# A change to a kernel

A Trainium2 kernel in raw Bass. Each change is traced through the code before it is run; then its result is given, and at the end why.

## The inputs

From the reference program:

~~~python
kernel_name = 'mk_adj_preln_d1_adj_r2_9495a3'
_drawn_inputs = setup_inputs
def setup_inputs(seed: int=0):
    np.random.seed(seed)
    _w = jnp.asarray
    def _rec_inputs():
        import jax
        import jax.numpy as jnp
        _gk = jax.random.key(seed)
        x = 7.22e-05 + 1 * jax.random.normal(jax.random.fold_in(_gk, 1), (8, 1024, 512), jnp.float32)
        _w = (1.0 + jnp.arange(1024, dtype=jnp.float32)) ** (-0.5)
        _w = _w / _w.mean()
        _pij = jnp.clip(0.00195312 * _w[:, None] * _w[None, :], 0.0, 1.0)
        _a = jax.random.uniform(jax.random.fold_in(_gk, 2), (8, 1024, 1024)) < _pij
        _a = jnp.logical_or(_a, jnp.eye(1024, dtype=bool))
        adj = _a.astype(jnp.int32)
        return (x, adj)
    x, adj = _rec_inputs()
    def _L0_gnn_setup():
        import jax, jax.numpy as jnp
        import numpy as np
        import math
        D_MODEL = 512
        N_HEADS = 16
        D_HEAD = D_MODEL // N_HEADS
        B, S = (4, 1024)
        key = jax.random.key(seed)
        ks = jax.random.split(key, 10)
        x = jax.random.normal(ks[0], (B, S, D_MODEL), dtype=jnp.float32)
        mask = jax.random.randint(ks[1], (B, S, S), 0, 2, dtype=jnp.int32)
        eye = jnp.eye(S, dtype=jnp.int32)[None]
        mask = jnp.maximum(mask, eye)
        std = 1.0 / math.sqrt(D_MODEL)
        Wq = jax.random.normal(ks[2], (D_MODEL, D_MODEL), dtype=jnp.float32) * std
        Wk = jax.random.normal(ks[3], (D_MODEL, D_MODEL), dtype=jnp.float32) * std
        Wv = jax.random.normal(ks[4], (D_MODEL, D_MODEL), dtype=jnp.float32) * std
        Wo = jax.random.normal(ks[5], (D_MODEL, D_MODEL), dtype=jnp.float32) * std
        bq = jnp.zeros((D_MODEL,), dtype=jnp.float32)
        bk = jnp.zeros((D_MODEL,), dtype=jnp.float32)
        bv = jnp.zeros((D_MODEL,), dtype=jnp.float32)
        bo = jnp.zeros((D_MODEL,), dtype=jnp.float32)
        return {'x': x, 'mask': mask, 'Wq': Wq, 'bq': bq, 'Wk': Wk, 'bk': bk, 'Wv': Wv, 'bv': bv, 'Wo': Wo, 'bo': bo}
    _L0_gnn_all = _L0_gnn_setup()
    _L0_gnn_in = {k: v for k, v in _L0_gnn_all.items() if k in ('Wq', 'bq', 'Wk', 'bk', 'Wv', 'bv', 'Wo', 'bo')}
    del _L0_gnn_all
    return {'x': x, 'adj': adj, 'L0_gnn_Wq': _L0_gnn_in['Wq'], 'L0_gnn_bq': _L0_gnn_in['bq'], 'L0_gnn_Wk': _L0_gnn_in['Wk'], 'L0_gnn_bk': _L0_gnn_in['bk'], 'L0_gnn_Wv': _L0_gnn_in['Wv'], 'L0_gnn_bv': _L0_gnn_in['bv'], 'L0_gnn_Wo': _L0_gnn_in['Wo'], 'L0_gnn_bo': _L0_gnn_in['bo']}
def setup_inputs(seed=0):
    import zlib
    import numpy as np
    out = dict(_drawn_inputs(seed))
    spreads = {'L0_gnn_bq': (0.0, 0.692),
     'L0_gnn_bk': (0.0, 0.8),
     'L0_gnn_bv': (0.0, 0.1),
     'L0_gnn_bo': (0.0, 0.1)}
    factors = {}
    for name, (base, spread) in spreads.items():
        noise = np.random.default_rng([zlib.crc32(name.encode()), seed]).standard_normal(out[name].shape)
        drawn = base * np.exp(spread * noise) if base else spread * noise
        out[name] = jnp.asarray(drawn.astype(out[name].dtype))
    for name, factor in factors.items():
        out[name] = (out[name] * factor).astype(out[name].dtype)
    return out
~~~

## The kernel

This version passes the check below. Parts that the changes do not touch are left out, as marked.

~~~python
import concourse.bass as bass
from concourse import mybir
from contextlib import ExitStack
B, S, D, H, P = 8, 1024, 512, 16, 128
DH = D // H
DC = D // P
QT = S // P
HG = P // DH
SCALE = float(DH) ** -0.5
EPS = 1e-5
MASKED = -1e30
F32 = mybir.dt.float32
# ... lines 13 to 15 left out
AX = mybir.AxisListType
def general_attention(nc, flag, x, adj, Wq, bq, Wk, bk, Wv, bv, Wo, bo, ident, out, scratch):
    qT_s, kT_s, v_s, o_s = scratch
    ctx = ExitStack()
    with ctx:
# ... lines 21 to 24 left out
        w = [sb(n, [P, DC, D]) for n in ("wq", "wk", "wv", "wo")]
        bqk = [sb(n, [P, DC]) for n in ("bq", "bk")]
        bv_row, bo_row = sb("bv_row", [P, D]), sb("bo_row", [P, D])
        idt = sb("ident", [P, P])
        x_in = sb("x_in", [P, D])
# ... lines 30 to 32 left out
        xn = sb("xn", [P, D])
        hT = sb("hT", [P, DC, P])
        qkT = [sb(n, [P, DC, P]) for n in ("qT", "kT")]
        v_out = sb("v_out", [P, D])
# ... lines 37 to 46 left out
        o_in, oT = sb("o_in", [P, D]), sb("oT", [P, DC, P])
        y, y_out = sb("y", [P, D]), sb("y_out", [P, D])
        ps = ctx.enter_context(nc.psum_tensor("g_ps", [P, 8, 512], F32))
        ps_t = ps[:, 0, :].rearrange("p (c n) -> p c n", c=DC)
        ps_q = [ps[:, 1 + j, :].rearrange("p (c n) -> p c n", c=DC) for j in range(2)]
# ... lines 52 to 81 left out
        def _(sp):
            def program():
                for n, wt in enumerate((Wq, Wk, Wv, Wo)):
                    sp.dma_start(w[n][:], wt.rearrange("(c p) n -> p c n", p=P)).then_inc(loaded, 16)
                for n, bias_ in enumerate((bq, bk)):
# ... lines 87 to 117 left out
        def _(dve):
            def program():
                nc.vector.memset(eps[:], EPS).then_inc(eps_set, 1)
                dve.wait_ge(loaded, WEIGHTS)
                with dve.Fori(0, TOKT) as i:
# ... lines 123 to 130 left out
                    for n in range(2):
                        for m in range(DC):
# ... lines 133 to 136 left out
                with dve.Fori(0, B) as b:
# ... lines 138 to 141 left out
                    with dve.Fori(0, H) as h:
                        for t in range(QT):
# ... lines 144 to 147 left out
                            nc.vector.reduce_max(rowmax[:], masked[:], AX.X).then_inc(max_ready, 1)
# ... lines 149 to 185 left out
        def _(pe):
            def program():
                pe.wait_ge(loaded, WEIGHTS)
                with pe.Fori(0, TOKT) as i:
                    pe.wait_ge(xn_ready, i + 1)
                    for c in range(DC):
# ... lines 192 to 194 left out
                    for n in range(2):
                        for m in range(DC):
                            for c in range(DC):
                                nc.tensor.matmul(ps_q[n][:, m, :], w[n][:, c, m * P:(m + 1) * P], hT[:, c, :], start=c == 0, stop=c == DC - 1)
                    for c in range(DC):
                        last = nc.tensor.matmul(ps_v, hT[:, c, :], w[2][:, c, :], start=c == 0, stop=c == DC - 1)
# ... lines 201 to 216 left out
                with pe.Fori(0, TOKT) as i:
                    pe.wait_ge(o_loaded, 32 * i + 32)
                    for c in range(DC):
# ... lines 220 to 222 left out
                    for c in range(DC):
                        last = nc.tensor.matmul(ps_y, oT[:, c, :], w[3][:, c, :], start=c == 0, stop=c == DC - 1)
# ... lines 225 to 229 left out
HALF = 512
UNITS = D // P
SWEEPS = S // HALF
PAIRS = HG // 2
TILES = SWEEPS * QT * PAIRS
SWEEP = QT * PAIRS
UP = 64.0
STACKED = 16 * 2 * P // DH
RING_KT = 4
X_SLOTS = 4
W_MAX = 120.0 / UP
LIM_W, LIM_B, LIM_N, LIM_QK = 0, 4, 5, 5 + 2 * HG
LIMITS = LIM_QK + HG
# ... lines 243 to 246 left out
NORMS = ("n", 0)
# ... lines 248 to 252 left out
SUMMED = {1: 0, 2: 2, 3: 4, 5: 6, 6: 8}
# ... lines 254 to 275 left out
    {("q", 0): 2, ("q", 1): 2, ("k", 0): 1, ("k", 1): 2, ("y", 0): 1, ("y", 1): 1, ("y", 2): 1, ("y", 3): 1, ("y", 4): 1, ("n", 0): 1},
    {("y", 5): 4, ("q", 0): 2, ("y", 6): 2, ("q", 1): 1, ("y", 7): 1, ("k", 0): 1, ("k", 1): 2, ("n", 0): 3},
    {("q", 0): 3, ("k", 0): 3, ("t", 0): 1, ("q", 1): 2, ("t", 1): 2, ("k", 1): 2, ("t", 2): 1, ("t", 3): 2, ("n", 0): 1, ("t", 4): 1},
    {("q", 0): 1, ("t", 5): 3, ("k", 0): 3, ("t", 6): 1, ("t", 7): 2, ("q", 1): 2, ("k", 1): 2, ("n", 0): 0},
]
STATS_AT = {(1, 15): 0, (1, 18): 1, (1, 21): 2, (1, 23): 3, (1, 26): 4, (1, 27): 5, (1, 28): 6, (1, 30): 7}
MEANS_AT, RSTD_AT, SHIFT_AT = (1, 31), (2, 1), (2, 5)
# ... lines 283 to 295 stand in the diff
LAST_BLOCKS = {6: ("p0", "p1"), 10: ("p2", "p3"), 14: ("p4", "p5", "dA", "d4", "d5"), 16: ("p6", "d6"), 17: ("p7", "d7")}
def terms_of(V):
    return LAST_TERMS if V >= LAST_SWEEP - 1 else TERMS
def blocks_of(V):
    return BLOCKS if V < LAST_SWEEP - 1 else UNIT_BLOCKS if V < LAST_SWEEP else LAST_BLOCKS
def terms_before(V):
    return sum(len(terms_of(W)) for W in range(V))
def sums_before(V):
    return SUMS * min(V, LAST_SWEEP - 1) + SUMMED_AT["A"] * max(0, V - LAST_SWEEP + 1)
def spread_out(chunk, slots):
    n = PIECES[chunk[2]]
    cuts = [n * i // len(slots) for i in range(len(slots) + 1)]
    return {at: (*chunk, a, z) for at, a, z in zip(slots, cuts, cuts[1:]) if a < z}
def chunk_plan():
    plan = {}
    for b in range(B):
        for up in range(UNITS):
            for (kind, t), (a, z) in PRODUCTS[up].items():
                if kind == "y" and b == 0 or b == B - 1 and (kind == "t" or up == UNITS - 1):
                    continue
                slots = [j for j in range(a, z + 1) if j % SWEEP not in BUSY] or [a]
                for at, run in spread_out((b, up, kind, t), [(b * UNITS + up) * TILES + j for j in slots]).items():
                    plan.setdefault(at, []).append(run)
    return plan
# ... lines 320 to 325 stand in the diff
        if c[2:] in lag[c[1]]:
            table.setdefault(ENDS[c] + lag[c[1]][c[2:]], []).append(c)
    return table
HIGH_AT, SQUARE_AT, LOW_AT = (after_products(lag) for lag in (HIGH_AFTER, SQUARE_AFTER, LOW_AFTER))
PRO_CHUNKS = [("t", n) for n in range(QT)] + [("q", 0), ("k", 0), ("q", 1), ("k", 1), ("v", 0), NORMS, ("v", 1)]
EARLY_BANK_OF = [4, 5, 6, 7, 0, 1, 2, 3, 4, 5, 6, 7, 4, 6, 5]
BANK_LEFT_BY = {("q", 0): ("t", 0), ("k", 0): ("t", 1), ("q", 1): ("t", 2), ("k", 1): ("t", 3), ("v", 0): ("q", 0), NORMS: ("q", 1), ("v", 1): ("k", 0)}
# ... lines 333 to 335 left out
LOWS_BEFORE = {c: n + 1 for n, c in enumerate(EARLY_LOWS)}
def count(kinds, chunks):
    return sum(c[0] in kinds for c in chunks)
def chunk_no(kinds, chunk):
    return count(kinds, PRO_CHUNKS) + sum(c[2] in kinds for c in SEQUENCE[:SEQUENCE.index(chunk)])
# ... lines 341 to 343 left out
def fast_attention(nc, x, adjT, Wq, bq, Wk, bk, Wv, bv, Wo, bo, ident, headones, out, parts, flag):
    ctx = ExitStack()
    with ctx:
# ... lines 347 to 350 left out
        w_hi = [sb(f"w{n}_hi", [P, DC, D], F16) for n in "qkvo"]
        w_lo = [sb(f"w{n}_lo", [P, DC, D], F16) for n in "qkvo"]
        WQ, WK, WV, WO = range(4)
        b_in = sb("b_in", [P, 3, DC])
        b_up = sb("b_up", [P, 3, DC])
        bo_row = sb("bo_row", [P, D])
# ... lines 357 to 362 left out
        limits = sb("limits", [P, LIMITS])
        largest = sb("largest", [P, 1])
        mask = sb("mask", [P, QT, S], BF16)
        edges = sb("edges", [P, EDGE_SLOTS, HALF], I32)
        hT_hi, hT_lo = sb("hT_hi", [P, DC, S], F16), sb("hT_lo", [P, DC, S], F16)
        oT_hi, oT_lo = sb("oT_hi", [P, DC, S], F16), sb("oT_lo", [P, DC, S], F16)
        x_in = sb("x_in", [P, X_SLOTS, D])
# ... lines 370 to 376 left out
        ring = sb("ring", [P, RING_KT * PAIRS, 2 * HALF])
        acc = sb("acc", [P, 2, PAIRS, 2 * HALF])
# ... lines 379 to 388 left out
        names = ("w_loaded_0 w_loaded_1 w_loaded_2 w_loaded_3 x_first_0 x_first_1 x_first_2 x_first_3 x_last q_high_stored k_high_stored q_low_stored k_low_stored w_hi_ready w_lo_ready const_ready ident_loaded biases_loaded const_loaded q_first_stored k_first_stored first_half_stacked second_half_stacked "
                 "stack_loaded chunk_ready high_ready low_ready v_ready norms_ready squared score_ready score_masked prob_ready "
                 "pv_done sum_done den_done ln_done rden_ready o_scaled o_hi_ready o_ready mask_ready x_stats x_mean ln_var rstd_ready shift_ready "
                 "x_normed x_biased y_ready part_added limits_ready limits_everywhere verdict_step")
# ... lines 393 to 396 left out
        edges_loaded = [sem(f"edges_loaded_{k}") for k in range(EDGE_SLOTS)]
# ... lines 398 to 400 left out
        out_t = out.rearrange("b (t p) d -> b t p d", p=P)
        adj_t = adjT.rearrange("b (t p) q -> b t p q", p=P)
        def at(b):
            return bass.ds(b, 1)
        def slot_of(kt, pair):
            return kt % RING_KT * PAIRS + pair
# ... lines 407 to 413 stand in the diff
        def x_last(t):
            return hT_hi[:].rearrange("p c s -> p (c s)").bitcast(F32)[:, t * D:(t + 1) * D] if t < QT // 2 else x_in[:, t % X_SLOTS, :]
        def unit_no(b, up):
            return b * UNITS + up
        def sweep_no(b, up, half):
            return (b * UNITS + up) * SWEEPS + half
# ... lines 420 to 425 left out
        def _(sp):
# ... lines 427 to 431 left out
            def load_stack(U, parity, kind, hl):
                sp.wait_ge(s[f"{kind}_{('high', 'low')[hl]}_stored"], 16 * U)
                for quarter, which in enumerate({"q": (0, 1, 0, 1), "k": (0, 0, 1, 1)}[kind]):
# ... lines 435 to 437 left out
            def load_edges(g, i):
                half, kt = divmod(i, QT)
                sp.dma_start(edges[:, i % EDGE_SLOTS, :], adj_t[at(g), kt, :, half * HALF:(half + 1) * HALF].rearrange("a p q -> p (a q)"))\
                    .then_inc(edges_loaded[i % EDGE_SLOTS], 16)
# ... lines 442 to 444 left out
            def load_first(kind, half):
                tokens = slice(half * HALF, (half + 1) * HALF)
                sp.wait_ge(s[kind + "_first_stored"], 16 * (half + 1))
                for quarter, hl in enumerate({"q": (0, 1, 0, 1), "k": (0, 0, 1, 1)}[kind]):
                    sp.dma_start(stack[kind][quarter * DH:(quarter + 1) * DH, 0, :, tokens],
                                 parts[kind][:, hl, tokens].rearrange("(h p) n -> p h n", h=HG))\
                        .then_inc(s[("first_half_stacked", "second_half_stacked")[half]], 16)
            def load_weights(n):
                sp.dma_start(staging(n), (Wq, Wk, Wv, Wo)[n].rearrange("(c p) n -> p c n", p=P)).then_inc(w_loaded[n], 16)
            for n in range(4):
                sp.dma_start(ring[:, (2, 3, 6, 7)[n], :].rearrange("p (c d) -> p c d", d=D), x_t[0, 2 * n:2 * n + 2].rearrange("t p d -> p t d"))\
# ... lines 456 to 458 left out
            load_edges(0, 0)
            load_weights(2)
            for i in range(1, EDGE_SLOTS):
                load_edges(0, i)
            for n, (half, kind) in enumerate(((0, "q"), (0, "k"), (1, "q"), (1, "k"))):
# ... lines 464 to 470 left out
                if n >= 2:
                    sp.wait_ge(s["mask_ready"], n - 1)
                    load_edges(0, n - 2 + EDGE_SLOTS)
            load_first("k", 1)
            load_weights(3)
            def graph(b, first, last):
                for up in range(UNITS):
                    U = unit_no(b, up)
                    for j in range(TILES):
                        G = U * TILES + j
                        for g, _, kind, t in [c for c in LOW_AT.get(G - 1, ()) if c[2] == "y"]:
                            sp.wait_ge(s["y_ready"], (g - 1) * QT + t + 1)
                            sp.dma_start(out_t[at(g - 1), t].rearrange("a p d -> p (a d)"), x_in[:, t % X_SLOTS, :])\
# ... lines 484 to 489 stand in the diff
                            if c[3] == 1:
                                sp.wait_ge(s["low_ready"], chunk_no(SPLIT, c) + 1)
                                store_part(c[2], 1)
                        for g, u, kind, t in [c for c in HIGH_AT.get(G - 3, ()) if c[2] in "qk"]:
                            if t == 1:
                                load_stack(unit_no(g, u) + 1, (u + 1) % 2, kind, 0)
                        for g, _, kind, t in [c for c in LOW_AT.get(G - 3, ()) if c[2] == "y"]:
                            sp.wait_ge(stored[t % X_SLOTS], 16 * ((g - 1) * (QT // X_SLOTS) + t // X_SLOTS + 1))
                            if t + X_SLOTS < QT:
                                load_x(g - 1, t + X_SLOTS)
                            else:
                                load_x(*((g, t) if last else (g + 1, t + X_SLOTS - QT)))
                        for g, u, kind, t in [c for c in LOW_AT.get(G - 3, ()) if c[2] in "qk"]:
# ... lines 503 to 516 stand in the diff
                                sp.dma_start(hT_hi[:].rearrange("p c s -> p (c s)").bitcast(F32).rearrange("p (c d) -> p c d", d=D),
                                             x_t[b, 0:QT // 2].rearrange("t p d -> p t d")).then_inc(s["x_last"], 16)
                            for t in range(2):
                                if LAST_Y["y", t][-1][0] == j - 2:
                                    sp.wait_ge(s["y_ready"], b * QT + t + 1)
                                    sp.dma_start(out_t[b, t], x_last(t)).then_inc(stored[t % X_SLOTS], 16)
                        if last:
# ... lines 524 to 534 left out
                        if up == UNITS - 1:
                            if j in (6, 8, 10, 12):
                                i = j // 2 - 3
                                sp.wait_ge(s["mask_ready"], (b + 1) * 2 * QT - EDGE_SLOTS + i + 1)
                                load_edges(b + 1, i)
                            for i, m in enumerate(MASK_AT[UNITS - 1]):
                                if m == j - 1:
                                    sp.wait_ge(s["mask_ready"], (b + 1) * 2 * QT + i + 1)
                                    load_edges(b + 1, i + EDGE_SLOTS)
# ... lines 544 to 553 left out
        def _(pe):
# ... lines 555 to 564 left out
            def chunk(b, up, kind, t, piece, to):
                U = unit_no(b, up)
                this = (b, up, kind, t)
                if piece == 0:
# ... lines 569 to 572 left out
                    if kind == "y":
                        pe.wait_ge(s["w_lo_ready"], 4)
# ... lines 575 to 587 left out
            def products(kind, t, hg, piece, to, bank, tile):
                cols = slice(hg * P, (hg + 1) * P)
                for m in range(piece, to):
                    if kind == "t":
                        i = nc.tensor.transpose(bank[:, m * P:(m + 1) * P], tile[:, m * P:(m + 1) * P], idt[:])
                    elif kind in "qk":
                        k, c = divmod(m, DC)
                        w, h = ((w_hi, hT_hi), (w_hi, hT_lo), (w_lo, hT_hi))[k]
                        i = nc.tensor.matmul(bank, w[WQ if kind == "q" else WK][:, c, cols], h[:, c, t * HALF:(t + 1) * HALF],
                                             start=m == 0, stop=m == 3 * DC - 1)
                    elif kind == "v":
                        tt, km = divmod(m, 3 * DC)
                        k, c = divmod(km, DC)
                        w, h = ((w_hi, hT_hi), (w_lo, hT_hi), (w_hi, hT_lo))[k]
                        tok = slice((t * QT // 2 + tt) * P, (t * QT // 2 + tt + 1) * P)
                        i = nc.tensor.matmul(bank[:, tt * P:(tt + 1) * P], h[:, c, tok], w[WV][:, c, cols], start=km == 0, stop=km == 3 * DC - 1)
# ... lines 604 to 606 left out
                    else:
                        k, c = divmod(m, DC)
                        w, o = ((w_hi, oT_hi), (w_lo, oT_hi), (w_hi, oT_lo))[k]
                        i = nc.tensor.matmul(bank, o[:, c, t * P:(t + 1) * P], w[WO][:, c, :], start=m == 0, stop=m == 3 * DC - 1)
                return i
            def scores(U, up, j):
                half, r = divmod(j, SWEEP)
                kt, pair = divmod(r, PAIRS)
                T = U * TILES + j
                if U == 0:
                    if j == 0:
                        pe.wait_ge(s["first_half_stacked"], 16 * 8)
                    if j == QT:
                        pe.wait_ge(s["second_half_stacked"], 16 * 8)
# ... lines 621 to 624 left out
                for hh in range(2):
                    h = 2 * pair + hh
                    i = nc.tensor.matmul(ps_s(j)[:, hh, :], stack["k"][:, up % 2, h, kt * P:(kt + 1) * P],
                                         stack["q"][:, up % 2, h, half * HALF:(half + 1) * HALF], start=True, stop=True)
                i.then_inc(s["score_ready"], 1)
            def weighted(U, up, half, kt, very_first):
                V = U * SWEEPS + half
                if kt == 0:
                    if half == 0:
                        pe.wait_ge(s["v_ready"], 2 * (U + 1))
                    if not very_first:
                        pe.wait_ge(s["o_scaled"], V)
                pe.wait_ge(s["prob_ready"], V * SWEEP + PAIRS * (kt + 1))
                for h in range(HG):
                    i = nc.tensor.matmul(ps[h * DH:(h + 1) * DH, BANK_O, :], v_sb[:, up % 2, kt, h * DH:(h + 1) * DH],
                                         head_of(ring[:, slot_of(kt, h // 2), :], h), start=kt == 0, stop=kt == QT - 1, tile_position=(0, h * DH))
                i.then_inc(s["pv_done"], 1)
            def last_y(what, t, a, z, bank):
                order = {"y": range(3 * DC), "part": [m for m in range(3 * DC) if m % DC < 2] + [m for m in range(3 * DC) if m % DC == 2], "rest": [m for m in range(3 * DC) if m % DC == DC - 1]}[what]
                for n in range(a, z):
                    k, c = divmod(order[n], DC)
                    w, o = ((w_hi, oT_hi), (w_lo, oT_hi), (w_hi, oT_lo))[k]
                    i = nc.tensor.matmul(bank, o[:, c, t * P:(t + 1) * P], w[WO][:, c, :], start=n == 0, stop=n == len(order) - 1)
                return i
            def last_y_run(n, what, t, piece, to):
                if piece == 0:
                    pe.wait_ge(s["o_ready"], B * UNITS if what == "y" else B * UNITS - 2)
                    if n < 2:
                        bank_free(SEQUENCE[n - 2])
                    elif n < 6:
                        pe.wait_ge(s["part_added"], n - 1)
                    else:
                        pe.wait_ge(s["y_ready"], (B - 1) * QT + n - 5)
                if what == "part" and to > 6:
                    pe.wait_ge(s["o_ready"], B * UNITS - 1)
                i = last_y(what, t, piece, to, ps[:, BANK_M + (len(SEQUENCE) + n) % 2, :])
                if to == (3 * DC if what == "y" else 3 * (DC - 1)):
                    i.then_inc(s["chunk_ready"], 1)
            def denominators(V, term, very_first):
                terms = terms_of(V)
                if term in "AB":
                    if term == "A" and not very_first:
                        pe.wait_ge(s["ln_done"], V)
                    pe.wait_ge(s["sum_done"], sums_before(V) + SUMMED_AT[term])
                for h in range(HG):
                    tile = acc[:, TERMS.index(term), h // 2, :] if term in "AB" else ring[:, slot_of(int(term), h // 2), :]
# ... lines 671 to 673 left out
            def blocks(U, up, half, r, very_first):
                for what, which in blocks_of(U * SWEEPS + half).get(r, ()):
                    if what == "p":
                        weighted(U, up, half, int(which), very_first)
                    else:
                        denominators(U * SWEEPS + half, which, very_first)
            def graph(b, first, last):
                for up in range(UNITS):
                    U = unit_no(b, up)
                    for j in range(TILES):
                        half, r = divmod(j, SWEEP)
                        if j + 1 < TILES:
                            scores(U, up, j + 1)
                        elif not (last and up == UNITS - 1):
                            scores(U + 1, up + 1, 0)
                        if half == 0 and not (first and up == 0):
                            blocks(U - 1, up + 1, 1, r + SWEEP, False)
                        if half == 1:
# ... lines 692 to 697 stand in the diff
                        if last and up == UNITS - 1:
                            for n, (what, t) in enumerate(LAST_Y):
                                for at, piece, to in LAST_Y[what, t]:
                                    if at == j:
                                        last_y_run(n, what, t, piece, to)
            def early(kind, t):
                m = PRO_CHUNKS.index((kind, t))
                bank = early_bank(m)
                if kind == "t":
                    pe.wait_ge(s["x_normed"], t + 1)
                else:
                    pe.wait_ge(s["low_ready"], LOWS_BEFORE[BANK_LEFT_BY[kind, t]])
                if kind == "n":
                    pe.wait_ge(s["squared"], 4)
                if kind in "qk":
                    pe.wait_ge(s["w_hi_ready"], "qk".index(kind) + 1)
                    pe.wait_ge(s["high_ready"], QT // 2 * (t + 1) + (2 if t else 0))
                    products(kind, t, 0, 0, DC, bank, None)
                    pe.wait_ge(s["low_ready"], LOWS_BEFORE["t", QT // 2 * (t + 1) - 1])
                    products(kind, t, 0, DC, 2 * DC, bank, None)
                    pe.wait_ge(s["w_lo_ready"], "qk".index(kind) + 1)
                    products(kind, t, 0, 2 * DC, 3 * DC, bank, None).then_inc(s["chunk_ready"], 1)
                else:
                    if kind == "v":
# ... lines 722 to 732 stand in the diff
            graph(B - 1, False, True)
# ... lines 734 to 739 stand in the diff
                last_y("rest", t, 0, 3, ps[:, t - QT // 2, :]).then_inc(s["chunk_ready"], 1)
        @block.scalar
        def _(act):
            def exp(U, j):
                half, r = divmod(j, SWEEP)
                act.wait_ge(s["score_masked"], U * TILES + j + 1)
                tile = ring[:, slot_of(*divmod(r, PAIRS)), :]
                nc.scalar.activation(tile, tile, ACT.Exp, scale=SCALE / UP / UP).then_inc(s["prob_ready"], 1)
            def high(bank, kind, t, up, hg, stored_before, spare):
# ... lines 749 to 752 left out
                elif kind in "qk":
# ... lines 754 to 756 left out
                    nc.scalar.activation(part[kind][:, 0, half], bank, ACT.Identity, bias=b_up[:, m, hg:hg + 1]).then_inc(s["high_ready"], 1)
# ... lines 758 to 773 left out
            def o_high(U, c, y_read):
# ... lines 775 to 777 left out
                nc.scalar.activation(oT_hi[:, c, :], o_raw[:], ACT.Identity, bias=b_up[:, 2, c:c + 1]).then_inc(s["o_hi_ready"], 1)
            def o_high_last(half):
                act.wait_ge(s["o_scaled"], SWEEPS * B * UNITS - 1 + half)
                tokens = slice(half * HALF, (half + 1) * HALF)
                nc.scalar.activation(oT_hi[:, UNITS - 1, tokens], o_raw[:, tokens], ACT.Identity, bias=b_up[:, 2, UNITS - 1:UNITS]).then_inc(s["o_hi_ready"], 1)
# ... lines 783 to 793 left out
            def to_mask(g, i):
                half, kt = divmod(i, QT)
                act.wait_ge(edges_loaded[i % EDGE_SLOTS], 16 * (g * (2 * QT // EDGE_SLOTS) + i // EDGE_SLOTS + 1))
                nc.scalar.activation(mask[:, kt, half * HALF:(half + 1) * HALF], edges[:, i % EDGE_SLOTS, :].bitcast(U32), ACT.Relu,
                                     bias=big[:], scale=-BIG).then_inc(s["mask_ready"], 1)
            def graph(b, first, last):
                for up in range(UNITS):
# ... lines 801 to 809 stand in the diff
                        if j == SWEEP + RECIPROCAL_AT:
                            reciprocal(U * SWEEPS)
                        if last and up == UNITS - 1 and j == SWEEP + SCALE_O_AT + 1:
                            o_high_last(0)
                        if j == O_HIGH_AT[up] and not (first and up == 0):
                            y_read = chunk_no(ALL, (b, 1, "y", QT - 1)) + 1 if up == 1 and not first else None
                            o_high(U - 1, (up - 1) % UNITS, y_read)
                        for c in HIGH_AT.get(U * TILES + j, ()):
                            g, u, kind, t = c
                            W = unit_no(g, u)
                            act.wait_ge(s["chunk_ready"], chunk_no(ALL, c) + 1)
                            high(chunk_bank(c), kind, t, u, (u + 1) % UNITS, 16 * W, 8 * SWEEPS * W if W else None)
                        for c in SQUARE_AT.get(U * TILES + j, ()):
# ... lines 823 to 831 stand in the diff
                            rstds(b + 1)
                        if (up, j) in NORMALISE_AT:
                            normalise(b, first, NORMALISE_AT[up, j])
                        if up == UNITS - 1:
                            for i, m in enumerate(MASK_AT[UNITS - 1]):
                                if m == j:
                                    to_mask(b + 1, i)
            nc.scalar.preload_act_table_set("natural_log_exp_and_others")
            def weights_high(n):
                act.wait_ge(w_loaded[n], 16)
                nc.scalar.activation(w_hi[n][:], staging(n), ACT.Copy, scale=UP).then_inc(s["w_hi_ready"], 1)
            def early_high(kind, t):
                m = PRO_CHUNKS.index((kind, t))
                act.wait_ge(s["chunk_ready"], m + 1)
                high(early_bank(m), kind, t, -1, 0, None, None)
            act.dma_start(idt[:], ident).then_inc(s["ident_loaded"], 16)
            for m, bias in enumerate((bq, bk, bv)):
                act.dma_start(b_in[:, m, :], bias).then_inc(s["biases_loaded"], 16)
            act.dma_start(head1[:], headones).then_inc(s["const_loaded"], 16)
            act.dma_start(bo_row[:], bo.partition_broadcast(P)).then_inc(s["const_loaded"], 16)
# ... lines 852 to 854 left out
            for t in range(QT // 2):
                early_high("t", t)
            weights_high(1)
            for t in range(QT // 2, QT):
                early_high("t", t)
            act.wait_ge(s["const_ready"], 5)
            early_high("q", 0)
            weights_high(2)
            early_high("k", 0)
            square(QT, "q", 0, None)
            square(QT + 1, "k", 0, None)
            early_high("q", 1)
# ... lines 867 to 873 stand in the diff
            graph(B - 1, False, True)
            U = B * UNITS - 1
            reciprocal(U * SWEEPS + 1)
            o_high_last(1)
        @block.vector
        def _(dve):
            def masked(U, j, very_first):
                half, r = divmod(j, SWEEP)
                kt, pair = divmod(r, PAIRS)
                V = U * SWEEPS + half
                before = (V - 1, kt + QT - RING_KT) if kt < RING_KT else (V, kt - RING_KT)
                if not (kt < RING_KT and very_first):
# ... lines 886 to 889 left out
                    else:
                        dve.wait_ge(s["sum_done"], sums_before(W) + SUMMED[k if k in SUMMED else k + 1] + pair + 1)
                dve.wait_ge(s["score_ready"], U * TILES + j + 1)
                nc.vector.tensor_tensor(ring[:, slot_of(kt, pair), :].rearrange("p (a n) -> p a n", n=HALF), ps_s(j),
                                        mask[:, kt:kt + 1, half * HALF:(half + 1) * HALF].to_broadcast([P, 2, HALF]), ALU.subtract)\
                    .then_inc(s["score_masked"], 1)
            def low(bank, ns, kind, t, hg, stored_before=None):
# ... lines 897 to 901 left out
                else:
# ... lines 903 to 905 left out
                    nc.vector.scalar_tensor_tensor(out=part[kind][:, 1, half], in0=bank, scalar=b_up[:, m, hg:hg + 1],
# ... lines 907 to 932 left out
            def scale_o(U, half):
                V = U * SWEEPS + half
# ... lines 935 to 938 left out
            def o_low(U, c):
                dve.wait_ge(s["o_hi_ready"], U + 1)
                nc.vector.scalar_tensor_tensor(out=oT_lo[:, c, :], in0=o_raw[:], scalar=b_up[:, 2, c:c + 1], in1=oT_hi[:, c, :],
                                               op0=ALU.add, op1=ALU.subtract).then_inc(s["o_ready"], 1)
            def o_low_last(half):
                dve.wait_ge(s["o_hi_ready"], B * UNITS + half)
                tokens = slice(half * HALF, (half + 1) * HALF)
                nc.vector.scalar_tensor_tensor(out=oT_lo[:, UNITS - 1, tokens], in0=o_raw[:, tokens], scalar=b_up[:, 2, UNITS - 1:UNITS],
                                               in1=oT_hi[:, UNITS - 1, tokens], op0=ALU.add, op1=ALU.subtract).then_inc(s["o_ready"], 1)
            def add_last(n, what, t):
                dve.wait_ge(s["chunk_ready"], len(PRO_CHUNKS) + len(SEQUENCE) + n + 1)
                if what == "rest":
                    dve.wait_ge(s["part_added"], t - QT // 2 + 1)
                else:
                    dve.wait_ge(s["x_biased"], (B - 1) * QT + 1 + list(LAST_BIAS_AT.values()).index(t))
                bank = ps[:, t - QT // 2, :] if what == "rest" else ps[:, BANK_M + (len(SEQUENCE) + n) % 2, :]
                i = nc.vector.scalar_tensor_tensor(out=x_last(t), in0=bank, scalar=1 / UP / UP, in1=x_last(t), op0=ALU.mult, op1=ALU.add)
                if what == "part":
                    i.then_inc(s["part_added"], 1)
                else:
                    i.then_inc(s["y_ready"], 1)
            def verdict(part):
                if part == 0:
                    dve.wait_ge(s["norms_ready"], B * UNITS)
                    nc.vector.tensor_reduce(limits[:, LIM_N:LIM_QK].rearrange("p (j h) -> p j h", j=2), norms[:].rearrange("p (j t h) -> p j h t", j=2, t=QT),
                                            AX.X, ALU.max).then_inc(s["limits_ready"], 1)
                elif part == 1:
                    dve.wait_ge(s["limits_everywhere"], 1)
                    nc.vector.scalar_tensor_tensor(out=limits[:, LIM_QK:LIMITS], in0=limits[:, LIM_N:LIM_N + HG], scalar=SCALE * SCALE,
                                                   in1=limits[:, LIM_N + HG:LIM_QK], op0=ALU.mult, op1=ALU.mult).then_inc(s["verdict_step"], 1)
                    nc.vector.tensor_scalar(limits[:, LIM_W:LIM_W + 4], limits[:, LIM_W:LIM_W + 4], BOUND_SQ / (W_MAX * UP), None, ALU.mult)\
                        .then_inc(s["verdict_step"], 1)
                elif part == 2:
                    dve.wait_ge(s["verdict_step"], 2)
                    nc.vector.reduce_max(largest[:], limits[:], AX.X).then_inc(s["verdict_step"], 1)
                else:
                    dve.wait_ge(s["verdict_step"], 3)
                    nc.vector.tensor_scalar(flag[:], largest[0:1, :], BOUND_SQ, None, ALU.is_gt).then_inc(s["verdict_step"], 1)
            def graph(b, first, last):
                for up in range(UNITS):
                    U = unit_no(b, up)
                    for j in range(TILES):
# ... lines 981 to 1005 stand in the diff
                            for n, (what, t) in enumerate(LAST_Y):
                                if LAST_Y[what, t][-1][0] == j - 1:
                                    add_last(n, what, t)
                            if j in (3, 20, 24, 26):
                                verdict((3, 20, 24, 26).index(j))
                        if not last:
# ... lines 1012 to 1017 left out
                        for c in LOW_AT.get(U * TILES + j, ()):
# ... lines 1019 to 1029 left out
            def weights_low(n):
                dve.wait_ge(s["w_hi_ready"], n + 1)
                nc.vector.scalar_tensor_tensor(out=w_lo[n][:], in0=staging(n), scalar=UP, in1=w_hi[n][:], op0=ALU.mult, op1=ALU.subtract)\
                    .then_inc(s["w_lo_ready"], 1)
# ... lines 1034 to 1037 left out
            def to_mask_first(kt):
                dve.wait_ge(edges_loaded[kt % EDGE_SLOTS], 16 * (kt // EDGE_SLOTS + 1))
                nc.vector.tensor_scalar(mask[:, kt, 0:HALF], edges[:, kt % EDGE_SLOTS, :], 0.0, BIG, ALU.is_equal, ALU.mult).then_inc(s["mask_ready"], 1)
            def early_low(kind, t):
                m = PRO_CHUNKS.index((kind, t))
# ... lines 1043 to 1052 left out
            nc.vector.tensor_scalar(b_up[:], b_in[:], UP, None, ALU.mult).then_inc(s["const_ready"], 1)
# ... lines 1054 to 1059 left out
            weights_low(2)
            early_low("q", 1)
            to_mask_first(0)
            to_mask_first(1)
            early_low("k", 1)
            graph(0, True, False)
            for b in range(1, B - 1):
# ... lines 1067 to 1075 stand in the diff
        @block.gpsimd
        def _(pool):
            def sums(U, j, very_first):
                half, r = divmod(j, SWEEP)
                kt, pair = divmod(r, PAIRS)
                V = U * SWEEPS + half
                group, n = kt // 4, sums_before(V) + SUMMED[kt] + pair
                pool.wait_ge(s["prob_ready"], U * TILES + j + 1)
# ... lines 1084 to 1091 stand in the diff
                nc.gpsimd.tensor_tensor(acc[:, group, pair, :], first_of, ring[:, slot_of(kt, pair), :], ALU.add).then_inc(s["sum_done"], 1)
            def bias_x(b, first, g, t):
                if g == B - 1:
                    if t < QT // 2:
                        pool.wait_ge(s["x_last"], 16)
                    else:
                        pool.wait_ge(x_loaded[t % X_SLOTS], 16 * (6 * (B - 1) + 1))
# ... lines 1099 to 1102 left out
            def graph(b, first, last):
                for up in range(UNITS):
                    U = unit_no(b, up)
                    for j in range(TILES):
# ... lines 1107 to 1111 left out
                        if last and up == UNITS - 1:
                            if j == 12:
                                pool.wait_ge(s["limits_ready"], 6)
                                nc.gpsimd.partition_all_reduce(limits[:, 0:LIM_QK], limits[:, 0:LIM_QK], P, RMAX).then_inc(s["limits_everywhere"], 1)
                        if last and up == UNITS - 1 and j % SWEEP // PAIRS >= 4:
                            continue
                        if j % SWEEP // PAIRS in SUMMED:
                            sums(U, j, first and up == 0 and j < SWEEP)
            pool.wait_ge(s["const_loaded"], 16 * 2)
# ... lines 1121 to 1124 left out
def program(nc, x, adj, adjT, Wq, bq, Wk, bk, Wv, bv, bv_cols, Wo, bo, ident, headones, out):
    scratch = [nc.dram_tensor(n, shape, F32, kind="Internal").ap()
               for n, shape in (("qT_s", [B, D, S]), ("kT_s", [B, D, S]), ("v_s", [B, S, D]), ("o_s", [B, S, D]))]
# ... lines 1128 to 1131 left out
def kernel(x, adj, L0_gnn_Wq, L0_gnn_bq, L0_gnn_Wk, L0_gnn_bk, L0_gnn_Wv, L0_gnn_bv, L0_gnn_Wo, L0_gnn_bo):
# ... lines 1133 to 1137 left out
    arrays = {
        "x": x, "adj": adj, "adjT": np.swapaxes(np.asarray(adj), 1, 2),
        "Wq": L0_gnn_Wq, "bq": np.asarray(L0_gnn_bq).reshape(DC, P).T, "Wk": L0_gnn_Wk, "bk": np.asarray(L0_gnn_bk).reshape(DC, P).T,
        "Wv": L0_gnn_Wv, "bv": L0_gnn_bv, "bv_cols": np.asarray(L0_gnn_bv).reshape(DC, P).T, "Wo": L0_gnn_Wo, "bo": L0_gnn_bo,
# ... lines 1142 to 1145 left out
    out = nc.dram_tensor("out", (B, S, D), F32, kind="ExternalOutput").ap()
# ... lines 1147 to 1149 left out
~~~

## The check

Each version is built for the chip and then run in the instruction-level simulator with its race detector on. The run must end, and the outputs must be finite and agree with the reference within bounds. A version can fail by a data race, a semaphore race, a deadlock, NaN or inf, wrong values, a read of memory that it has not written, or a refusal by the build. The simulator fills memory that was never written with NaN and refuses most reads of bytes that still belong to an earlier tile.

## Change 1, to the kernel above

~~~diff
--- before.py
+++ after.py
@@ -283,13 +283,14 @@
 NORMALISE_AT = {(2, 5): 0, (2, 7): 1, (2, 9): 2, (2, 11): 3, (2, 19): 4, (2, 28): 5, (2, 30): 6, (3, 6): 7}
 BIAS_AT = {(0, 5): 0, (0, 7): 1, (0, 10): 2, (0, 11): 3, (0, 22): 4, (0, 26): 5, (0, 29): 6, (1, 0): 7}
 MASK_AT = {3: [17, 18, 20, 22, 23, 25, 27, 29], 0: [1, 4, 5, 7, 11, 12, 14, 15]}
-MASK_FIRST = [13, 15, 17, 19, 21, 23, 25, 27]
+MASK_FIRST = [2 * i - 3 for i in range(2, 2 * QT)]
+LIMIT_AT = 23
 RECIPROCAL_AT, SCALE_O_AT = 2, 5
 O_HIGH_AT, O_LOW_AT = [5, 15, 6, 5], [7, 19, 13, 7]
 EDGE_SLOTS = 4
 LAST_Y = {("part", 4): ((1, 0, 3), (3, 3, 6), (8, 6, 9)), ("part", 5): ((4, 0, 3), (5, 3, 5), (7, 5, 6), (9, 6, 9)),
           ("part", 6): ((12, 0, 3), (13, 3, 6), (15, 6, 9)), ("part", 7): ((17, 0, 2), (20, 2, 4), (21, 4, 6), (23, 6, 8), (24, 8, 9)),
-          ("y", 0): ((25, 0, 6), (27, 6, 12)), ("y", 1): ((28, 0, 6), (29, 6, 12)), ("y", 2): ((31, 0, 12),), ("y", 3): ((TILES, 0, 12),)}
+          ("y", 0): ((25, 0, 6), (27, 6, 12)), ("y", 1): ((28, 0, 6), (29, 6, 12)), ("y", 2): ((TILES, 0, 12),), ("y", 3): ((TILES, 0, 12),)}
 LAST_BIAS_AT = {(1, 24): 4, (1, 25): 5, (3, 8): 6, (3, 9): 7, (3, 14): 0, (3, 15): 1, (3, 24): 2, (3, 25): 3}
 LAST_TERMS = "A4567"
 UNIT_BLOCKS = {6: ("p0", "p1"), 10: ("p2", "p3"), 14: ("p4", "p5", "dA", "d4", "d5"), 18: ("p6", "d6", "p7", "d7")}
@@ -320,6 +321,8 @@
 PLAN = chunk_plan()
 SEQUENCE = [c[:4] for at in sorted(PLAN) for c in PLAN[at] if c[5] == PIECES[c[2]]]
 ENDS = {c[:4]: at for at in PLAN for c in PLAN[at] if c[5] == PIECES[c[2]]}
+def masks_at(first):
+    return zip(range(2, 2 * QT), MASK_FIRST) if first else zip(range(QT, 2 * QT), MASK_AT[0])
 def after_products(lag):
     table = {}
     for c in SEQUENCE:
@@ -407,7 +410,9 @@
         def head_of(tile, h):
             return tile[:, h % 2 * HALF:(h % 2 + 1) * HALF]
         def staging(n):
-            tile = ring[:, 4 * n:4 * n + 2, :] if n < 2 else acc[:, n - 2, :, :]
+            if n == 3:
+                return oT_lo[:].rearrange("p c s -> p (c s)").bitcast(F32).rearrange("p (c n) -> p c n", n=D)
+            tile = ring[:, 4 * n:4 * n + 2, :] if n < 2 else acc[:, 0, :, :]
             return tile.rearrange("p a (c n) -> p (a c) n", n=D)
         def x_first(t):
             return ring[:, (2, 3, 6, 7)[t // 2], t % 2 * D:(t % 2 + 1) * D]
@@ -484,6 +489,8 @@
                                 .then_inc(stored[t % X_SLOTS], 16)
                         for c in [c for c in HIGH_AT.get(G - 1, ()) if c[2] in "qk"]:
                             if c[3] == 1:
+                                if c[:3] == (0, 0, "q"):
+                                    sp.wait_ge(s["second_half_stacked"], 16 * 8)
                                 sp.wait_ge(s["high_ready"], chunk_no(SPLIT, c) + 1)
                                 store_part(c[2], 0)
                         for c in [c for c in LOW_AT.get(G - 1, ()) if c[2] in "qk"]:
@@ -503,14 +510,10 @@
                             if t == 1:
                                 load_stack(unit_no(g, u) + 1, (u + 1) % 2, kind, 1)
                         if up == 0:
-                            kt = j // PAIRS + 1
-                            if first and j % PAIRS == 0 and 2 <= kt < QT:
-                                sp.wait_ge(s["mask_ready"], kt + 1)
-                                load_edges(0, kt + EDGE_SLOTS)
-                            for i, m in enumerate(MASK_FIRST if first else MASK_AT[0]):
-                                if m == j - 1 and QT + i + EDGE_SLOTS < 2 * QT:
-                                    sp.wait_ge(s["mask_ready"], b * 2 * QT + QT + i + 1)
-                                    load_edges(b, QT + i + EDGE_SLOTS)
+                            for i, m in masks_at(first):
+                                if m == j - 1 and i + EDGE_SLOTS < 2 * QT:
+                                    sp.wait_ge(s["mask_ready"], b * 2 * QT + i + 1)
+                                    load_edges(b, i + EDGE_SLOTS)
                         if last and up == UNITS - 1:
                             if j == 1:
                                 sp.wait_ge(s["chunk_ready"], len(PRO_CHUNKS) + len(SEQUENCE))
@@ -692,6 +695,8 @@
                             blocks(U, up, 0, r + SWEEP, first and up == 0)
                         blocks(U, up, half, r, first and up == 0 and half == 0)
                         if first and up == 0 and j == 0:
+                            early("v", 0)
+                            early("n", 0)
                             early("v", 1)
                         for run in PLAN.get(U * TILES + j, ()):
                             chunk(*run)
@@ -722,11 +727,10 @@
                         pe.wait_ge(s["w_lo_ready"], 3)
                     products(kind, t, 0, 0, PIECES[kind], bank, x_first(t) if kind == "t" else None).then_inc(s["chunk_ready"], 1)
             pe.wait_ge(s["ident_loaded"], 16)
-            for kind, t in PRO_CHUNKS[:QT + 5]:
+            for kind, t in PRO_CHUNKS[:QT + 4]:
                 early(kind, t)
+            pe.wait_ge(s["const_loaded"], 16 * 2)
             scores(0, 0, 0)
-            pe.wait_ge(s["const_loaded"], 16 * 2)
-            early("n", 0)
             graph(0, True, False)
             for b in range(1, B - 1):
                 graph(b, False, False)
@@ -734,6 +738,7 @@
             U = B * UNITS - 1
             for r in range(SWEEP, 2 * SWEEP):
                 blocks(U, UNITS - 1, 1, r, False)
+            last_y_run(QT - 2, "y", 2, 0, 3 * DC)
             last_y_run(QT - 1, "y", 3, 0, 3 * DC)
             pe.wait_ge(s["o_ready"], UNITS * B + 1)
             for t in range(QT // 2, QT):
@@ -801,9 +806,9 @@
                     U = unit_no(b, up)
                     for j in range(TILES):
                         exp(U, j)
-                        if first and up == 0 and j == 0:
-                            early_high("v", 1)
-                        if first and up == 0 and j == 4:
+                        if first and up == 0 and j < 2:
+                            early_high("v", j)
+                        if first and up == 1 and j == 3:
                             weights_high(3)
                         if j == RECIPROCAL_AT and not (first and up == 0):
                             reciprocal(U * SWEEPS - 1)
@@ -823,9 +828,9 @@
                             g, u, kind, t = c
                             square(chunk_no(SPLIT, c), kind, t, chunk_no("n", (g, u, *NORMS)))
                         if up == 0:
-                            for i, m in enumerate(MASK_FIRST if first else MASK_AT[0]):
+                            for i, m in masks_at(first):
                                 if m == j:
-                                    to_mask(b, QT + i)
+                                    to_mask(b, i)
                         if last:
                             continue
                         if (up, j) == RSTD_AT:
@@ -867,7 +872,6 @@
             square(QT + 2, "q", 1, None)
             early_high("k", 1)
             square(QT + 3, "k", 1, None)
-            early_high("v", 0)
             graph(0, True, False)
             for b in range(1, B - 1):
                 graph(b, False, False)
@@ -981,25 +985,21 @@
                         if up == 0 and j % PAIRS == 0:
                             dve.wait_ge(s["mask_ready"], b * 2 * QT + j // PAIRS + 1)
                         masked(U, j, first and up == 0 and j < SWEEP)
-                        if first and up == 0 and j == 0:
+                        if first and up == 0 and j == 1:
                             largest_norms(early_bank(PRO_CHUNKS.index(NORMS)), PRO_CHUNKS.index(NORMS))
-                        if first and up == 0 and j == 6:
+                        if first and up == 1 and j == 7:
                             weights_low(3)
-                        if first and up == 0 and j % PAIRS == 1 and 2 <= j // PAIRS + 2 < QT:
-                            to_mask_first(j // PAIRS + 2)
                         if j == SCALE_O_AT and not (first and up == 0):
                             scale_o(U - 1, 1)
                         if j == SWEEP + SCALE_O_AT:
                             scale_o(U, 0)
                         if j == O_LOW_AT[up] and not (first and up == 0):
                             o_low(U - 1, (up - 1) % UNITS)
-                        if first and up == 0 and j in (12, 14, 16, 18):
-                            n = (j - 12) // 2
-                            nc.vector.tensor_reduce(limits[:, LIM_W + n:LIM_W + n + 1], w_hi[n][:], AX.XY, ALU.max, apply_absolute_value=True)\
-                                .then_inc(s["limits_ready"], 1)
-                        if first and up == 0 and j == 21:
-                            nc.vector.tensor_reduce(limits[:, LIM_B:LIM_B + 1], b_up[:, 2, :], AX.X, ALU.max, apply_absolute_value=True)\
-                                .then_inc(s["limits_ready"], 1)
+                        if up == 0 and b in (1, 2, 3, 4) and j == LIMIT_AT:
+                            n = b - 1
+                            nc.vector.tensor_reduce(limits[:, LIM_W + n:LIM_W + n + 1], w_hi[n][:], AX.XY, ALU.max, apply_absolute_value=True)                                .then_inc(s["limits_ready"], 1)
+                        if up == 0 and b == 5 and j == LIMIT_AT:
+                            nc.vector.tensor_reduce(limits[:, LIM_B:LIM_B + 1], b_up[:, 2, :], AX.X, ALU.max, apply_absolute_value=True)                                .then_inc(s["limits_ready"], 1)
                         if last and up == UNITS - 1:
                             if j == SWEEP + SCALE_O_AT + 3:
                                 o_low_last(0)
@@ -1067,9 +1067,9 @@
                 graph(b, False, False)
             graph(B - 1, False, True)
             U = B * UNITS - 1
-            add_last(QT - 2, "y", 2)
             scale_o(U, 1)
             o_low_last(1)
+            add_last(QT - 2, "y", 2)
             add_last(QT - 1, "y", 3)
             for t in range(QT // 2, QT):
                 add_last(QT + t - QT // 2, "rest", t)
@@ -1084,8 +1084,8 @@
                 begins = kt % 4 == 1
                 if begins and pair == 0 and not very_first:
                     pool.wait_ge(s["den_done"], terms_before(V - 1) + group + 1)
-                if begins and pair == 0 and very_first:
-                    pool.wait_ge(s["w_lo_ready"], 3 + group)
+                if begins and pair == 0 and group == 0 and very_first:
+                    pool.wait_ge(s["w_lo_ready"], 3)
                 if not begins:
                     pool.wait_ge(s["sum_done"], n - 1)
                 first_of = ring[:, slot_of(kt - 1, pair), :] if begins else acc[:, group, pair, :]
~~~

### Trace

1. The hunks in order.
 - `MASK_FIRST` becomes 1,3,…,27, for i=2..15; `LIMIT_AT` is added; `("y",2)` moves from slot 31 to `TILES`.
 - `masks_at` pairs i with j.
 - `staging(3)` moves from acc[1] to `oT_lo` viewed as F32.
 - SP gains a wait on `second_half_stacked`; its edge loads follow `masks_at`.
 - PE: v0 and the norms move into graph j=0; the `const_loaded` wait moves up; y2 runs in the tail.
 - ACT: v0/v1 evacuate at j=0/1; `weights_high(3)` goes to unit 1, j=3; the masks use i directly.
 - DVE: `largest_norms` at j=1, `weights_low(3)` at unit 1 j=7, no late `to_mask_first`, limit reductions in graphs 1..5, the tail is reordered.
 - Pool: only group 0 waits on `w_lo_ready`.

2. Mask counts. DVE makes masks 0 and 1 before the graph. ACT makes mask i at j=2i-3: i=2 at 1, i=8 at 13, i=15 at 27. DVE waits `mask_ready` >= j//2+1 at even j: j=4 needs 3 (made at 1), j=16 needs 9 (made at 13), j=30 needs 16 (made at 27). At j=2 it needs 2, both its own. Every mask is scheduled three tiles before its first reader.

3. Edge slots. Before the graph SP loads 0..3, then 4 and 5 after counts 1 and 2. In the graph `m == j - 1` gives i=2 at j=2: wait 3, load 6; i=7 at j=12: wait 8, load 11; i=11 at j=20: wait 12, load 15. i=12 fails `i + EDGE_SLOTS < 2 * QT`. ACT at i=6 (j=9) waits slot 2 for 16*(0+1+1)=32, the second load, issued at SP j=2. For b>=1, range(8,16) zipped with `MASK_AT[0]` gives the old numbers. No slot is skipped or reloaded early.

4. Can the SP waits for counts 1 and 2 be met by ACT's increments? ACT's first follows `exp(0,1)`, which waits `score_masked` 2. That comes from `masked(0,1)`, behind both `to_mask_first` calls on DVE. The Trainium skill's tensor engine page calls DVE's queue strict FIFO. ACT's increment is therefore always the third.

5. `staging(3)`. `oT_lo` is [128,4,1024] F16, 8192 bytes per partition, or 2048 F32; the weight needs 4*512=2048. The view `(c n)` with n=512 matches the DMA's [P,4,512]. The DMA signals `w_loaded[3]`=16, and `weights_high(3)` waits on it. `weights_low(3)` waits `w_hi_ready` 4, so ACT's read is finished; DVE's own read is finished once `o_low` passes its wait on `o_hi_ready`, which ACT raises after a later `score_masked`. Printed writers of `oT_lo` are `o_low`, first at unit 1, j=19, and `o_low_last`. DVE reaches j=7 first, and its wait there covers ACT's read. `y` products start with b=1 and wait `w_lo_ready` 4. The view is free throughout the loan.

6. Does moving weight 3 block anything? ACT reaches unit 1, j=3 after exp 35; DVE has by then issued masks well short of its wait at j=7. DVE's wait asks only for ACT's j=3 work, which needs `masked` up to j=3, already behind it. Pool group 0 still waits 3, which covers weight 2's reads of acc[0]. Group 1 writes acc[1], which no staging uses now. No cycle.

7. Early chunks. `PRO_CHUNKS[:QT+4]` is t0..t7,q0,k0,q1,k1, 12 increments. PE then runs `scores(0,0,0)`, `scores(0,0,1)`, v0, norms, v1: counts 13, 14, 15, still the list order. ACT waits 13 after `exp(0,0)` and 15 after `exp(0,1)`. DVE waits for the norms behind `masked(0,1)`, whose scores PE issued before v0. The norms wait `squared` 4, all issued by ACT before its graph. `const_loaded` 32 is waited before them, from DMAs ACT issued at its start. v0 needs `w_lo_ready` 3, from `weights_low(2)` before DVE's graph.

8. Banks. v0 takes bank 4, norms 6, v1 bank 5, waiting on the low reads of q0, q1 and k0. Scores 0 and 1 come earlier than v0, but q1's `high_ready` 10 and the t7 low wait already precede them, so the transposed tiles in banks 0..3 have been read. `weighted` at r=6 waits `v_ready` 2. Could the first planned chunk overwrite the norms in bank 6? Its bank wait is among left-out lines. If it waits on `norms_ready`, DVE needs only scores 0 and 1 and the norms product, all ahead of any chunk on PE, so delaying the read one tile closes no loop.

9. The new SP wait asks 128 = 8 DMAs of `load_first` for half 1, two kinds by four quarters, all issued before SP's graph. It can be met and only delays a store into `parts` until the first stack has read it. Later SP stores follow it in issue order.

10. Limits. The b loops are Python ranges, so graph 1..6 see integers. n=0..3 in b=1..4 and the bias in b=5 make five increments, plus `verdict(0)` in b=7: six, as Pool waits. `w_hi[3]` was written in graph 0, and DVE has waited `w_hi_ready` 4. All columns 0..4 are written before the reduction.

11. Tail. y2 is n=6: `y_ready` >= 56+1, so y0 has been added and its parity bank is free; y3 wants 58, y1, added at DVE j=30. Both need `o_ready` 32, given by `o_low_last(0)`. DVE now does `scale_o(U,1)` and `o_low_last(1)` first; they depend on PE blocks at r=16 and 17 and ACT's last reciprocal, all before y2 or independent of it. `o_ready` 33 then lets PE go on to the rest. `chunk_ready` offsets 7 and 8 and the `y_ready` order y0,y1,y2,y3 are kept. SP's in-graph stores cover only t=0,1, so y2's move leaves them alone.

12. Weighing. The riskiest new access is the F32 load over `oT_lo`; DVE's `weights_low(3)` at unit 1 j=7, behind `w_hi_ready` 4, and the `o_hi_ready` wait of `o_low` at j=19 close it. Next is the later norms read in bank 6, whose guard is unprinted but causes no cycle. No printed line gives a fault; the forecast is a pass.

Verdict before the run: it passes the check (chance of passing: 86 in 100).

### Result

The version passed the check. It also gave the right result on a Trainium2 chip.

## Why change 1 passed

A near version failed with a data race:

~~~text
RaceCondition: Single-core race (core 0)
WRITE(q_parts) without proper synchronization with prior op READ(q_parts) that updates second_half_stacked to 48, but this WRITE only waited on second_half_stacked >= 0. Both are SDMA packets (numbered per (queue, engine) ring, over the whole run, in the order their producers registered them): prior is packets on HWDGE queue of SP (qSPDynamicHW) engines 0,1,2,3,4,5,6,7,8,9,10,11,12,13,14,15 (#26 on engine 0); current is packets on HWDGE queue of SP (qSPDynamicHW) engines 0,1,2,3,4,5,6,7,8,9,10,11,12,13,14,15 (#36 on engine 0): the two DMAs spray these bytes over their engines differently (or t [cut]
[cut]
~~~

From that version to this one:

~~~diff
--- before.py
+++ after.py
@@ -490,4 +490,6 @@
                         for c in [c for c in HIGH_AT.get(G - 1, ()) if c[2] in "qk"]:
                             if c[3] == 1:
+                                if c[:3] == (0, 0, "q"):
+                                    sp.wait_ge(s["second_half_stacked"], 16 * 8)
                                 sp.wait_ge(s["high_ready"], chunk_no(SPLIT, c) + 1)
                                 store_part(c[2], 0)
~~~

The change could most easily have broken the reuse of `parts["q"]`. The four `load_first("q", 1)` DMAs read it, and `store_part("q", 0)` for chunk (0, 0, "q") then overwrites it. `sp.wait_ge(s["second_half_stacked"], 16 * 8)` before that store requires all eight half-1 reads (two kinds, four quarters, 16 each), so the four of `parts["q"]` have finished.

The near version differs by that wait alone. Its message names the WRITE of `q_parts` against a READ that brings `second_half_stacked` to 48, the write having waited only for >= 0.

What protected the store in the old kernel is likely the old place of `weights_high(3)`. At tile 4 ACT waited on `w_loaded[3]`, whose DMA SP issued after `load_first("k", 1)`. The DMA page says a later descriptor's completion shows that earlier ones in the same engine's queue have finished reading. SP's `high_ready` wait carried that order on. The change moves this wait to unit 1, tile 3. PE's own wait comes only with `scores` for tile 8, probably too late; the chunk's slots are not printed.

The deciding rule, from the DMA page and the message, is that issue order does not order two DMAs that spray the shared bytes over their engines differently, so the store needs the reads' full semaphore count or that of a later DMA in the same engines' queues. The message confirms the missing wait. The near version on a chip: not run.

The `oT_lo` loan holds too: `weights_low(3)` at unit 1, tile 7 precedes `o_low` at tile 19 on DVE, and `o_low` first waits for `o_hi_ready`, which ACT raises after the `score_masked` of tile 15.

The trace in hindsight. Step 9 decided it: 8 DMAs times 16 is 128, and the store waits for that. It treated the wait mainly as something that "can be met" and never asked which order the change removed. Step 6 asked only whether moving weight 3 blocks anything and missed the lost `w_loaded[3]` wait.
Step 2, "Every mask is scheduled three tiles before its first reader", is false for masks 0 and 1, made before the graph; it holds for 2 to 15.
Step 11, "SP's in-graph stores cover only t=0,1", is false: the `LOW_AT` loop also stores the previous graph's tiles; the pair holds for the printed in-graph stores of the last graph's own output.
Steps 8 and 9 rested on left-out lines: the bank-6 guard, and where q's half-1 load is issued. The pass settles the bank-6 doubt for the simulator.

To carry over. When a wait on a late DMA is moved later, check whether it also ordered earlier DMAs' reads on the same queue, and, where the overwriting DMA sprays the shared bytes over its engines differently, whether each buffer they read is overwritten only after their own full semaphore count or that of a later DMA in the same engines' queues.
